# A change to a kernel

A Trainium2 kernel in raw Bass. Each change is traced through the code before it is run; then its result is given, and at the end why.

## The inputs

From the reference program:

~~~python
kernel_name = 'mk_seq_preln_d4_jaxref_r8_5b3041'
~~~

The reference program's inputs, by name, type and shape:

~~~text
L0_attn_x: float32 [4, 256, 512]
L0_attn_Wq: float32 [4096, 512]
L0_attn_Wk: float32 [1024, 512]
L0_attn_Wv: float32 [1024, 512]
L0_attn_Wo: float32 [512, 4096]
L0_ffn_router_w: float32 [4, 512]
L0_ffn_A: float32 [4, 16, 512]
L0_ffn_B: float32 [4, 512, 16]
L1_attn_wq: float32 [512, 512]
L1_attn_wk: float32 [512, 128]
L1_attn_wv: float32 [512, 128]
L1_attn_wo: float32 [512, 512]
L1_ffn_weight: float32 [512, 512]
L1_ffn_lora_A: float32 [8, 512, 16]
L1_ffn_lora_B: float32 [8, 16, 512]
L1_ffn_gw1: float32 [32, 512]
L1_ffn_gb1: float32 [32]
L1_ffn_ln_gamma: float32 [32]
L1_ffn_ln_beta: float32 [32]
L1_ffn_gw2: float32 [8, 32]
L1_ffn_gb2: float32 [8]
L2_attn_wq: float32 [512, 512]
L2_attn_wk: float32 [128, 512]
L2_attn_wv: float32 [128, 512]
L2_attn_wo: float32 [512, 512]
L2_ffn_w1: float32 [1376, 512]
L2_ffn_w3: float32 [1376, 512]
L2_ffn_w2: float32 [512, 1376]
L2_ffn_lora_A1: float32 [16, 512]
L2_ffn_lora_B1: float32 [1376, 16]
L2_ffn_lora_A3: float32 [16, 512]
L2_ffn_lora_B3: float32 [1376, 16]
L2_ffn_lora_A2: float32 [16, 1376]
L2_ffn_lora_B2: float32 [512, 16]
L3_attn_Wq: float32 [512, 512]
L3_attn_bq: float32 [512]
L3_attn_Wk: float32 [256, 512]
L3_attn_bk: float32 [256]
L3_attn_Wv: float32 [256, 512]
L3_attn_bv: float32 [256]
L3_ffn_gate_w: float32 [512, 8]
L3_ffn_up_w: float32 [512, 1024]
L3_ffn_down_w: float32 [1024, 512]
L3_ffn_fc1_w: float32 [512, 256]
L3_ffn_fc2_w: float32 [256, 512]
L3_ffn_expert_w: float32 [256, 256]
L3_ffn_ln_gamma: float32 [512]
L3_ffn_ln_beta: float32 [512]
~~~

## The kernel

This version passes the check below. Parts that the changes do not touch are left out, as marked.

~~~python
from contextlib import ExitStack
import concourse.bass as bass
from concourse import mybir
F32 = mybir.dt.float32
BF16 = mybir.dt.bfloat16
F32R = mybir.dt.float32r
ALU = mybir.AluOpType
ACT = mybir.ActivationFunctionType
AX = mybir.AxisListType
BATCH, SEQ, DIM = 4, 256, 512
P = 128
KC = DIM // P
QT = SEQ // P
TILES = BATCH * QT
# ... lines 15 to 20 left out
HEADS, HD = 32, 16
# ... lines 22 to 26 left out
E0, RANK = 4, 16
E1 = 8
# ... lines 29 to 34 left out
class Chain:
    def __init__(self, eng, sem, per_turn, before=0):
        self.eng, self.sem, self.per, self.before, self.k = eng, sem, per_turn, before, 0
    def start(self, turn):
        self.turn, self.k = turn, 0
    def link(self, ins):
        self.k += 1
        ins.then_inc(self.sem, 1)
        self.eng.wait_ge(self.sem, self.turn * self.per + (self.before + self.k))
    def end(self):
        assert self.k == self.per, (self.k, self.per)
def four_layers(nc, dram, out):
    with ExitStack() as stack:
        def sem(name):
            return stack.enter_context(nc.semaphore(name))
        def keep(name, shape, dtype=F32):
# ... lines 51 to 54 left out
        ident = keep("ident", [P, P])
# ... lines 56 to 63 left out
        top = [base]
        where = {}
        def place(name, shape, dtype=F32, at=None):
            size = 1
            for s in shape[1:]:
                size *= s
            size = (size * (2 if dtype == BF16 else 4) + 63) // 64 * 64
            if at is None:
                at = top[0]
                top[0] += size
            where[name] = at
            return nc.alloc_sbuf_tensor_at(name, shape, dtype, offset=at), at + size
        ps = stack.enter_context(nc.psum_tensor("ps", [P, 8, 512], F32))
# ... lines 77 to 79 left out
        normed = sem("normed")
        rstd_ready = sem("rstd_ready")
        var_ready = sem("var_ready")
        pool_norm_chain = sem("pool_norm_chain")
        flipped = sem("flipped")
        xT_ready = sem("xT_ready")
        residual = sem("residual")
        def updates(sub, b=0):
            return (G0 + sub - 1) * TILES + b * QT
        half_ready = sem("half_ready")
        def norm_stats(dve, sub, b):
            if sub == 0:
                dve.wait_ge(x_in[b], 16 * QT)
            else:
                dve.wait_ge(residual, updates(sub))
            for i in range(QT):
                nc.vector.bn_stats(stats[:, i, :], x[:, bass.ds(b * QT + i, 1), :].rearrange("p a d -> p (a d)"))
            dve.drain()
            for i in range(QT):
                nc.vector.bn_aggr(mean_var[:, i, :], stats[:, i, :]).then_inc(var_ready, 1)
        def norm_apply(dve, sub, b, xn):
            turn = sub * BATCH + b
            for i in range(QT):
                tile = x[:, bass.ds(b * QT + i, 1), :].rearrange("p a d -> p (a d)")
                dve.wait_ge(rstd_ready, turn * QT + (i + 1))
                nc.vector.tensor_scalar(xn[:, i, :], tile, mean_var[:, i, 0:1], rstd[:, i, :],
                                        ALU.subtract, ALU.mult).then_inc(normed, 1)
        def norm_vector(dve, sub, b, xn):
            norm_stats(dve, sub, b)
            norm_apply(dve, sub, b, xn)
# ... lines 110 to 116 left out
        def norm_tensor(pe, sub, b, xn, bank=0, step=1):
            turn = sub * BATCH + b
            for i in range(QT):
                pe.wait_ge(normed, turn * QT + (i + 1))
                for k in range(KC):
                    last = nc.tensor.transpose(ps[:, bank + i * step, k * P:(k + 1) * P], xn[:, i, k * P:(k + 1) * P], ident[:, :])
                last.then_inc(flipped, 1)
        def norm_scalar(act, sub, b, xT, bank=0, step=1):
            turn = sub * BATCH + b
            for i in range(QT):
                act.wait_ge(flipped, turn * QT + (i + 1))
                nc.scalar.activation(xT[:, :, i * P:(i + 1) * P], ps[:, bank + i * step, :].rearrange("p (k t) -> p k t", k=KC),
                                     ACT.Copy).then_inc(xT_ready, 1)
# ... lines 130 to 135 left out
        def split_xT(dve, sub, b, hi, lo, bank, ready, step=1):
# ... lines 137 to 141 left out
        def layer0_attention():
# ... lines 143 to 170 left out
            xn, end = place("l0_xn", [P, QT, DIM])
# ... lines 172 to 240 left out
                    load_groups(sp, "f0")
# ... lines 242 to 259 left out
                    def turn_of(p, more):
                        for n in range(HEADS0):
                            if n + 1 < HEADS0:
                                if (n + 1) % R0 == 0:
                                    add_rope(p, place_of(n + 1) - 1)
                                add_rope(p, place_of(n + 1))
                            s = n % 2
                            pool.wait_ge(sum_inverted, p * HEADS0 + (n + 1))
                            nc.gpsimd.tensor_tensor(prob[:, s, 0:P], prob[:, s, 0:P],
                                                    rowsum[:, s, 0:1].to_broadcast([P, P]), ALU.mult)
                            nc.gpsimd.tensor_tensor(prob[:, s, P:3 * P], prob[:, s, P:3 * P],
                                                    rowsum[:, s, 1:2].to_broadcast([P, 2 * P]), ALU.mult).then_inc(scaled, 1)
                        if more:
                            add_rope(p + 1, 0)
                            add_rope(p + 1, 1)
# ... lines 275 to 515 left out
        top[0] = LAYER0_END
        l0_ar, _ = place("l0_ar", [P, KC, E0 * RANK + E0])
        l0_b, _ = place("l0_b", [P, DIM])
        lower4, _ = place("lower4", [P, E0 * E0])
        top[0] = base
        l1_qkv, _ = place("l1_qkv", [P, KC, DIM + 2 * KV_HEADS[0] * HD])
        l1_wo, _ = place("l1_wo", [P, KC, DIM])
        l1_w, _ = place("l1_w", [P, KC, DIM])
        l1_ag, _ = place("l1_ag", [P, KC, E1 * RANK + 4 * E1])
        l1_b, _ = place("l1_b", [P, DIM])
        l1_gvec, _ = place("l1_gvec", [P, 3 * 4 * E1 + E1])
        l1_gw2, _ = place("l1_gw2", [4 * E1, E1])
        top[0] = base
        l2_w13, _ = place("l2_w13", [P, KC, 2 * HID2])
        l2_w2, _ = place("l2_w2", [P, HC2, DIM])
        l2_a13, _ = place("l2_a13", [P, KC, 96])
        l2_b13, _ = place("l2_b13", [96, HID2])
        l2_a2, _ = place("l2_a2", [P, HC2, RANK])
        l2_b2, _ = place("l2_b2", [96, DIM])
        after = top[0]
        top[0] = base
        l3_up, _ = place("l3_up", [P, KC, INT3])
        l3_down, _ = place("l3_down", [P, IC3, DIM])
        l3_fc1, _ = place("l3_fc1", [P, KC, LAT3 + E3])
        l3_expert, _ = place("l3_expert", [P, LC3, LAT3])
        l3_fc2, _ = place("l3_fc2", [P, LC3, DIM])
        l3_gb, behind3 = place("l3_gb", [P, 2 * DIM])
        top[0] = after
        l2_qkv, _ = place("l2_qkv", [P, KC, DIM + 2 * KV_HEADS[1] * HD])
        l2_wo, _ = place("l2_wo", [P, KC, DIM])
        rope, _ = place("rope", [P, QT, 2, HD])
        lower8, _ = place("lower8", [P, E1 * E1])
        work = top[0]
        l3_qkv, top[0] = place("l3_qkv", [P, KC, DIM + 2 * KV_HEADS[2] * HD], at=after)
        l3_bias, top[0] = place("l3_bias", [P, DIM + 2 * KV_HEADS[2] * HD], at=top[0])
# ... lines 551 to 575 left out
        def await_group(eng, group):
            eng.wait_ge(arrived[group], 16 * len(arriving[group]))
        top[0] = work
        xn, _ = place("xn", [P, QT, DIM])
        xT, _ = place("xT", [P, KC, SEQ])
        attn, _ = place("attn", [P, QT, DIM], at=where["xn"])
        aT, _ = place("aT", [P, KC, SEQ])
        oT, _ = place("oT", [P, UNITS, SEQ])
        SHIFT = STACK
        qsT, _ = place("qsT", [P, HEADS, SEQ], BF16)
        ksT, _ = place("ksT", [P, 16, SEQ], BF16)
        val, _ = place("val", [P, QT, 16, VPAD])
        vf, _ = place("vf", [P, QT, 256])
        negmaxT, _ = place("negmaxT", [96, SEQ], BF16)
        negmax, _ = place("negmax", [P, QT, 3, HEADS], BF16)
        rowmax, _ = place("rowmax", [P, QT, HEADS])
        maxrest, _ = place("maxrest", [P, QT, HEADS])
        rowrcp, _ = place("rowrcp", [P, QT, HEADS])
        qs, _ = place("qs", [P, QT, HEADS, STACK], BF16)
        ks, _ = place("ks", [P, QT, 16, STACK], BF16)
        probT, _ = place("probT", [P, 4, 3 * SEQ])
        qf, _ = place("qf", [P, QT, DIM])
        kf, _ = place("kf", [P, QT, 256])
        rot, _ = place("rot", [P, DIM + 256])
        rest, _ = place("rest", [P, DIM + 256])
# ... lines 601 to 629 left out
        def attention(a, sub, wqkv, wo, weights, bias, early_loads):
# ... lines 631 to 639 left out
            with nc.Block() as block:
# ... lines 641 to 648 left out
                def _(pool):
# ... lines 650 to 655 left out
                    def front(b):
                        norm_gpsimd(pool, sub, b)
                        turn = b + t0
                        for i in range(QT):
                            if rotary:
                                pool.wait_ge(rope_muled, turn * QT + (i + 1))
                                nc.gpsimd.tensor_tensor(qf[:, i, :], qf[:, i, :], rot[:, 0:DIM], ALU.add)
                                nc.gpsimd.tensor_tensor(kf[:, i, 0:kvd], kf[:, i, 0:kvd], rot[:, DIM:DIM + kvd],
                                                        ALU.add).then_inc(qk_float, 1)
# ... lines 665 to 669 left out
                            nc.gpsimd.tensor_tensor(restk, kf[:, i, 0:kvd].rearrange("p (h d) -> p h d", d=HD),
                                                    ks[:, i, 0:kv, HD:2 * HD], ALU.subtract).then_inc(rest_ready, 1)
                            pool.wait_ge(part_cut, turn * 6 + (3 * i + 2))
                            nc.gpsimd.tensor_tensor(restq, restq, qs[:, i, :, 3 * HD:4 * HD], ALU.subtract)
                            nc.gpsimd.tensor_tensor(restk, restk, ks[:, i, 0:kv, 2 * HD:3 * HD],
                                                    ALU.subtract).then_inc(rest_ready, 1)
# ... lines 676 to 679 left out
                def _(dve):
                    def front_rope(b, i):
# ... lines 682 to 699 left out
                        else:
                            nc.vector.tensor_tensor(qf[:, i, :], pq, l3_bias[:, 0:DIM], ALU.add)
                            nc.vector.tensor_tensor(vf[:, i, 0:kvd], ps[:, 7, kvd:2 * kvd], l3_bias[:, DIM + kvd:DIM + 2 * kvd],
                                                    ALU.add).then_inc(v_staged, 1)
                            nc.vector.tensor_tensor(kf[:, i, 0:kvd], pk, l3_bias[:, DIM:DIM + kvd], ALU.add).then_inc(qk_float, 1)
# ... lines 705 to 711 left out
                    def row_maxima(b, i, before=False):
                        turn = b + t0
                        for hg in range(UNITS):
# ... lines 715 to 720 left out
                            nc.vector.reduce_max(out_, s[:, :, :, 0:(i + 1) * P], AX.X).then_inc(maxed, 1)
                        dve.wait_ge(maxed, turn * (2 * UNITS) + (i + 1) * UNITS)
                        nc.vector.tensor_scalar(negmax[:, i, 0, :], rowmax[:, i, :], -1.0, None, ALU.mult).then_inc(max_chain, 1)
                        dve.wait_ge(max_chain, turn * (3 * QT) + (3 * i + 1))
                        nc.vector.scalar_tensor_tensor(maxrest[:, i, :], rowmax[:, i, :], -1.0, negmax[:, i, 0, :],
                                                       ALU.mult, ALU.subtract).then_inc(max_chain, 1)
# ... lines 727 to 729 left out
                        nc.vector.tensor_tensor(negmax[:, i, 2, :], maxrest[:, i, :], negmax[:, i, 1, :],
                                                ALU.subtract).then_inc(negmax_ready, 1)
# ... lines 732 to 734 left out
                    def divide(b, c):
                        turn = b + t0
                        half, i = c // 2, c % 2
# ... lines 738 to 740 left out
                        nc.vector.reciprocal(rcp, o[:, :, HD]).then_inc(rcp_chain, 1)
# ... lines 742 to 745 left out
                    def add_output(b, i):
                        turn = b + t0
                        tile = x[:, bass.ds(b * QT + i, 1), :].rearrange("p a d -> p (a d)")
                        if rotary:
                            dve.wait_ge(out_done, turn * QT + (i + 1))
                            nc.vector.tensor_tensor(tile, ps[:, 4 + i, :], tile, ALU.add).then_inc(residual, 1)
                        else:
                            dve.wait_ge(attn_ready, turn * 4 + 4)
                            view = tile.rearrange("p (g k d) -> p k g d", g=rep, d=HD)
                            nc.vector.tensor_tensor(view, view, attn[:, i, :].rearrange("p (k g d) -> p k g d", g=rep, d=HD),
                                                    ALU.add).then_inc(residual, 1)
# ... lines 757 to 784 left out
                    await_group(dve, "a1" if rotary else bias)
# ... lines 786 to 801 left out
                def _(act):
                    def stage_values(b, i):
                        if rotary:
                            act.wait_ge(rope_muled, (b + t0) * QT + (i + 1))
                            nc.scalar.activation(vf[:, i, 0:kvd], ps[:, 7, kvd:2 * kvd], ACT.Copy).then_inc(v_staged, 1)
                    def cut(b, i, part, pieces=(0, 1)):
# ... lines 808 to 821 left out
                        half = HEADS // 2
# ... lines 823 to 825 left out
                        if 1 in pieces:
                            nc.scalar.activation(k4[:, :, rows_k, :], k3.to_broadcast([P, kv, n, HD]), ACT.Copy).then_inc(part_cut, 1)
# ... lines 828 to 834 left out
                    def keep_values(b, last_turn):
# ... lines 836 to 838 left out
                        nc.scalar.activation(val[:, :, 0:kv, 0:HD], vf[:, :, 0:kvd].rearrange("p i (h d) -> p i h d", d=HD),
                                             ACT.Copy).then_inc(val_ready, 1)
                    def exps(b, e):
# ... lines 842 to 846 left out
                        nc.scalar.activation(probT[:, e % 4, :], ps[:, bank:bank + 2, :].rearrange("p a t -> p (a t)")[:, 0:3 * SEQ],
                                             ACT.Exp, scale=SCALES[a]).then_inc(exped, 1)
# ... lines 849 to 851 left out
                    def back(b, more):
# ... lines 853 to 871 left out
                        if rotary:
                            for i in range(QT):
                                act.wait_ge(attn_flipped, turn * QT + (i + 1))
                                nc.scalar.activation(aT[:, :, i * P:(i + 1) * P], ps[:, 6 + i, :].rearrange("p (k t) -> p k t", k=KC),
                                                     ACT.Copy).then_inc(aT_ready, 1)
# ... lines 877 to 887 left out
                def _(pe):
# ... lines 889 to 959 left out
                    def flip_output(b, c):
                        half, i = c // 2, c % 2
                        pe.wait_ge(oT_ready, (b + t0) * UNITS + 4 * (half + 1))
# ... lines 963 to 973 left out
                    def back(b, more, before):
                        turn = b + t0
                        for hg in range(UNITS):
                            score(b, 0, hg)
                            if hg == 1 and more:
                                if before:
                                    pe.wait_ge(aT_ready, turn * QT)
                                norm_tensor(pe, sub, b + 1, xn, 6)
                            if hg % 2 and before:
                                output_piece(b - 1, 0, hg // 2)
                        for hg in range(UNITS):
# ... lines 985 to 987 left out
                            if hg == 5:
                                if before:
                                    pe.wait_ge(residual, updates(sub, b - 1) + 1)
# ... lines 991 to 993 left out
                        if before:
                            pe.wait_ge(residual, updates(sub, b - 1) + 2)
# ... lines 996 to 1022 left out
                        if rotary:
                            for i in range(QT):
                                pe.wait_ge(attn_ready, turn * 4 + (3 + i))
                                for k in range(KC):
                                    last = nc.tensor.transpose(ps[:, 6 + i, k * P:(k + 1) * P], attn[:, i, k * P:(k + 1) * P], ident[:, :])
# ... lines 1028 to 1031 left out
                    await_group(pe, weights)
                    pe.wait_ge(val_set, 3 * a + 3)
                    norm_tensor(pe, sub, 0, xn, 6)
                    for i in range(QT):
                        project_q(0, i)
                        project_kv(0, i)
                    flip_stack(0, range(2 * SU))
                    pe.wait_ge(stackT_vector, su0 + SU)
                    pe.wait_ge(stackT_scalar, su0 + SU)
                    back(0, True, False)
                    with pe.Fori(1, BATCH - 1) as b:
                        back(b, True, rotary)
                    back(BATCH - 1, False, rotary)
                    if rotary:
                        for i in range(QT):
                            for k in range(KC):
                                output_piece(BATCH - 1, i, k)
        top[0] = work + QT * DIM * 4 + KC * SEQ * 4
        logits, _ = place("logits", [P, QT, E1])
# ... lines 1051 to 1063 stand in the diff
        topg, _ = place("topg", [P, TILES, 2])
        weighed, _ = place("weighed", [P, TILES, 2, E1])
        wexp, _ = place("wexp", [P, TILES, E1])
        counts, _ = place("counts", [P, 2 * E1])
        ones, _ = place("ones", [P, P])
        hid, _ = place("hid", [P, QT, 4 * E1])
        hidT, _ = place("hidT", [4 * E1, SEQ])
        hstats, _ = place("hstats", [P, QT, 6])
        hmv, _ = place("hmv", [P, QT, 2])
        hrstd, _ = place("hrstd", [P, QT, 1])
        gap, _ = place("gap", [P, QT, 2])
        parts = after + (DIM + 2 * KV_HEADS[2] * HD) * KC * 4
        top[0] = parts
        w13_hi, _ = place("w13_hi", [P, KC, 2 * HID2], F32R)
        w2_hi, _ = place("w2_hi", [P, HC2, DIM], F32R)
        a13_hi, _ = place("a13_hi", [P, KC, 96], F32R)
        a2_hi, _ = place("a2_hi", [P, HC2, RANK], F32R)
        b13_parts, _ = place("b13_parts", [96, HID2], F32R)
        w13_lo, w2_lo, a13_lo, a2_lo = (place(f"{n}_lo", shape, F32R, at=at)[0] for n, shape, at in (
            ("w13", [P, KC, 2 * HID2], where["l2_w13"]), ("w2", [P, HC2, DIM], where["l2_w2"]),
            ("a13", [P, KC, 96], where["l2_a13"]), ("a2", [P, HC2, RANK], where["l2_a2"])))
        xn2, _ = place("xn2", [P, QT, DIM])
        xT2_hi, _ = place("xT2_hi", [P, KC, SEQ], F32R)
        xT2_lo, _ = place("xT2_lo", [P, KC, SEQ], F32R)
        lowT, _ = place("lowT", [96, 2, SEQ], F32R)
        low2T, _ = place("low2T", [96, SEQ])
        lmask, _ = place("lmask", [96, 2])
        tanh_, _ = place("tanh_", [P, 2, SEQ])
        gate_, _ = place("gate_", [P, 2, SEQ])
        g_hi, _ = place("g_hi", [P, 4, SEQ], F32R)
        g_lo, _ = place("g_lo", [P, 4, SEQ], F32R)
        top[0] = behind3
        up_hi, _ = place("up_hi", [P, KC, INT3], F32R)
        down_hi, _ = place("down_hi", [P, IC3, DIM], F32R)
        fc1_hi, _ = place("fc1_hi", [P, KC, LAT3 + E3], F32R)
        expert_hi, _ = place("expert_hi", [P, LC3, LAT3], F32R)
        fc2_hi, _ = place("fc2_hi", [P, LC3, DIM], F32R)
        up_lo, down_lo, fc1_lo, expert_lo, fc2_lo = (place(f"{n}_lo", shape, F32R, at=at)[0] for n, shape, at in (
# ... lines 1102 to 1104 left out
        xn3, _ = place("xn3", [P, QT, DIM])
        xT3_hi, _ = place("xT3_hi", [P, KC, SEQ], F32R)
        xT3_lo, _ = place("xT3_lo", [P, KC, SEQ], F32R)
        lat_hi, _ = place("lat_hi", [P, LC3, SEQ], F32R)
        lat_lo, _ = place("lat_lo", [P, LC3, SEQ], F32R)
        exp_hi, _ = place("exp_hi", [P, LC3, SEQ], F32R)
        exp_lo, _ = place("exp_lo", [P, LC3, SEQ], F32R)
        logitsT, _ = place("logitsT", [E3, SEQ])
        logits3, _ = place("logits3", [P, QT, E3])
        top8, _ = place("top8", [P, QT, E3])
        routing, _ = place("routing", [P, QT])
        relu_, _ = place("relu_", [P, 2, SEQ])
        square, _ = place("square", [P, 2, SEQ])
        h_hi, _ = place("h_hi", [P, 4, SEQ], F32R)
        h_lo, _ = place("h_lo", [P, 4, SEQ], F32R)
        shared, _ = place("shared", [P, QT, DIM])
        ystats, _ = place("ystats", [P, QT, 6])
        ymv, _ = place("ymv", [P, QT, 2])
        yrstd, _ = place("yrstd", [P, QT, 1])
        tensors["lmask"] = lmask
        lo_ready = sem("xT_lo_ready")
        def each_turn(eng, turn_of):
            turn_of(0, True, True)
            with eng.Fori(1, BATCH - 1) as b:
                turn_of(b, False, True)
# ... lines 1130 to 1146 stand in the diff
        def each_but_last(eng, turn_of):
            with eng.Fori(0, BATCH - 1) as b:
                turn_of(b, True)
            turn_of(BATCH - 1, False)
        def layer0_feed_forward(sub):
            mid_done = sem("f0_mid_done")
            mid_kept = sem("f0_mid_kept")
            chain_sem = sem("f0_chain")
            shifted = sem("f0_shifted")
            exped0 = sem("f0_exped")
            gated = sem("f0_gated")
            mid_flipped = sem("f0_mid_flipped")
            midT_ready = sem("f0_midT_ready")
            done = sem("f0_done")
            EA = E0 * RANK
            with nc.Block() as block:
                @block.sync
                def _(sp):
                    load_groups(sp, "a1")
                @block.gpsimd
                def _(pool):
                    nc.gpsimd.memset(mid[:, :, :], 0.0).then_inc(val_set0, 1)
                    norm_gpsimd(pool, sub, 0)
                    with pool.Fori(1, BATCH) as b:
# ... lines 1171 to 1249 stand in the diff
            main_done = sem("f1_main_done")
            main_added = sem("f1_main_added")
            logits_kept = sem("f1_logits_kept")
            chain_sem = sem("f1_chain")
            hvar = sem("f1_hvar")
            pool_chain = sem("f1_pool_chain")
            hrstd_ready = sem("f1_hrstd_ready")
            hid_ready = sem("f1_hid_ready")
            hid_flipped = sem("f1_hid_flipped")
            hidT_ready = sem("f1_hidT_ready")
            logits_done = sem("f1_logits_done")
            gap_ready = sem("f1_gap_ready")
            gap_exped = sem("f1_gap_exped")
# ... lines 1263 to 1267 left out
            mid_flipped = sem("f1_mid_flipped")
            midT_ready = sem("f1_midT_ready")
            done = sem("f1_done")
            EA, HG = E1 * RANK, 4 * E1
            with nc.Block() as block:
                @block.gpsimd
                def _(pool):
                    nc.gpsimd.memset(ones[:, :], 1.0).then_inc(ones_set, 1)
                    def turn_of(b, more):
                        pool.wait_ge(hvar, b + 1)
                        nc.gpsimd.tensor_tensor(hrstd[:, :, 0], hmv[:, :, 1], eps[:, :].to_broadcast([P, QT]), ALU.add).then_inc(pool_chain, 1)
                        pool.wait_ge(pool_chain, b + 1)
                        nc.gpsimd.tensor_tensor(hrstd[:, :, 0], hrstd[:, :, 0], minus_half[:, :].to_broadcast([P, QT]),
                                                ALU.pow).then_inc(hrstd_ready, 1)
                        if more:
                            norm_gpsimd(pool, sub, b + 1)
                    norm_gpsimd(pool, sub, 0)
                    each_but_last(pool, turn_of)
                @block.vector
                def _(dve):
                    await_group(dve, "f1")
                    chain = Chain(dve, chain_sem, 14)
                    gb1, gamma, beta, gb2 = (l1_gvec[:, HG * j:HG * j + (HG if j < 3 else E1)] for j in range(4))
                    def turn_of(b, more):
                        chain.start(b)
                        dve.wait_ge(low_done, b + 1)
                        for i in range(QT):
                            nc.vector.tensor_tensor(hid[:, i, :], ps[:, 4 + i, EA:EA + HG], gb1, ALU.add)
# ... lines 1296 to 1302 left out
                        for i in range(QT):
                            last = nc.vector.tensor_copy(tmp1[:, bass.ds(b * QT + i, 1), :].rearrange("p a d -> p (a d)"), ps[:, 4 + i, 0:EA])
                        last.then_inc(low_kept, 1)
                        if more:
                            norm_stats(dve, sub, b + 1)
                        dve.wait_ge(hrstd_ready, b + 1)
                        for i in range(QT):
                            last = nc.vector.tensor_scalar(hid[:, i, :], hid[:, i, :], hmv[:, i, 0:1], hrstd[:, i, :],
                                                           ALU.subtract, ALU.mult)
                        chain.link(last)
                        chain.link(nc.vector.tensor_tensor(hid[:, :, :], hid[:, :, :], gamma.unsqueeze(1).to_broadcast([P, QT, HG]), ALU.mult))
                        chain.link(nc.vector.tensor_tensor(hid[:, :, :], hid[:, :, :], beta.unsqueeze(1).to_broadcast([P, QT, HG]), ALU.add))
                        nc.vector.tensor_scalar(hid[:, :, :], hid[:, :, :], 0.0, None, ALU.max).then_inc(hid_ready, 1)
                        if more:
                            norm_apply(dve, sub, b + 1, xn)
                        dve.wait_ge(main_done, b + 1)
                        for i in range(QT):
                            nc.vector.tensor_tensor(tile_of(b, i), ps[:, 2 + i, :], tile_of(b, i), ALU.add).then_inc(main_added, 1)
                        dve.wait_ge(logits_done, b + 1)
                        nc.vector.tensor_tensor(logits[:, :, :], ps[:, 7, 0:QT * E1].rearrange("p (i e) -> p i e", e=E1),
                                                gb2.unsqueeze(1).to_broadcast([P, QT, E1]), ALU.add).then_inc(logits_kept, 1)
                        dve.wait_ge(logits_kept, b + 1)
                        rank_experts(chain, E1, lower8)
                        pick = [chosen[:, bass.ds(b * QT, QT), c, :] for c in range(2)]
                        for c in range(2):
                            last = nc.vector.tensor_scalar(pick[c], ranks[:, :, :], float(c), None, ALU.is_equal)
# ... lines 1329 to 1333 left out
                        nc.vector.tensor_tensor(gap[:, :, 1], gap[:, :, 1], gap[:, :, 0], ALU.subtract).then_inc(gap_ready, 1)
# ... lines 1335 to 1342 left out
                    dve.wait_ge(main_added, TILES)
# ... lines 1344 to 1357 left out
                    nc.vector.tensor_tensor(t3, t3, wexp[:, :, :].rearrange("p t e -> p (t e)").unsqueeze(2)
                                            .to_broadcast([P, TILES * E1, RANK]), ALU.mult).then_inc(weighted, 1)
                    tail.k += 1
                    tail.end()
                    for T in range(TILES):
                        dve.wait_ge(done, T + 1)
                        nc.vector.tensor_tensor(x[:, T, :], ps[:, 4 + T % 4, :], x[:, T, :], ALU.add).then_inc(residual, 1)
                @block.scalar
                def _(act):
                    def turn_of(b, more):
                        act.wait_ge(hid_flipped, b + 1)
                        nc.scalar.activation(hidT[:, :], ps[0:HG, 6, 0:SEQ], ACT.Copy).then_inc(hidT_ready, 1)
                        if more:
                            norm_scalar(act, sub, b + 1, xT)
                        act.wait_ge(gap_ready, b + 1)
                        nc.scalar.activation(gap[:, :, 1], gap[:, :, 1], ACT.Exp).then_inc(gap_exped, 1)
                    norm_scalar(act, sub, 0, xT)
                    each_but_last(act, turn_of)
                    for half in range(2):
                        act.wait_ge(mid_flipped, half + 1)
                        nc.scalar.activation(midT1[:, 4 * half:4 * half + 4, :], ps[:, 1 + half, :].rearrange("p (t c) -> p t c", t=4),
                                             ACT.Copy).then_inc(midT_ready, 1)
                @block.tensor
                def _(pe):
                    await_group(pe, "f1")
# ... lines 1383 to 1389 left out
                    def turn_of(b, more, first=False):
                        pe.wait_ge(xT_ready, (b + sub * BATCH) * QT + QT)
                        if not first:
                            pe.wait_ge(low_kept, b)
                        times_x(b, l1_ag, 4).then_inc(low_done, 1)
                        if not first:
                            pe.wait_ge(main_added, b * QT)
                        times_x(b, l1_w, 2).then_inc(main_done, 1)
                        pe.wait_ge(hid_ready, b + 1)
                        for i in range(QT):
                            last = nc.tensor.transpose(ps[0:HG, 6, i * P:(i + 1) * P], hid[:, i, :], ident[:, :])
                        last.then_inc(hid_flipped, 1)
                        if more:
                            norm_tensor(pe, sub, b + 1, xn)
                        pe.wait_ge(hidT_ready, b + 1)
                        if not first:
                            pe.wait_ge(logits_kept, b)
                        for i in range(QT):
                            last = nc.tensor.matmul(ps[:, 7, i * E1:(i + 1) * E1], hidT[:, i * P:(i + 1) * P], l1_gw2[:, :], start=True, stop=True)
                        last.then_inc(logits_done, 1)
# ... lines 1410 to 1415 left out
                    pe.wait_ge(chain_sem, BATCH * 14)
# ... lines 1417 to 1419 left out
                    for half in range(2):
                        for T in range(4 * half, 4 * half + 4):
                            last = nc.tensor.transpose(ps[:, 1 + half, (T % 4) * P:(T % 4 + 1) * P], tmp1[:, T, :], ident[:, :])
                        last.then_inc(mid_flipped, 1)
                    for T in range(TILES):
                        pe.wait_ge(midT_ready, T // 4 + 1)
                        if T >= 4:
                            pe.wait_ge(residual, updates(sub) + T - 3)
                        nc.tensor.matmul(ps[:, 4 + T % 4, :], midT1[:, T, :], l1_b[:, :], start=True, stop=True).then_inc(done, 1)
        def layer2_feed_forward(sub):
# ... lines 1430 to 1443 left out
            done = sem("f2_done")
# ... lines 1445 to 1450 left out
            with nc.Block() as block:
# ... lines 1452 to 1458 left out
                    def turn_of(b, first, more):
                        for c in range(HC2):
                            r = rows(c)
                            pool.wait_ge(g_hi_ready, b * HC2 + (c + 1))
                            subtract_high(nc.gpsimd, g_lo[0:r, c % 4, :], gate_[0:r, c % 2, :], g_hi[0:r, c % 4, :]).then_inc(g_lo_ready, 1)
                            if more and c == 4:
                                norm_gpsimd(pool, sub, b + 1)
                    each_turn(pool, turn_of)
                @block.vector
                def _(dve):
# ... lines 1469 to 1475 left out
                    def turn_of(b, first, more):
# ... lines 1477 to 1481 left out
                        for c in range(HC2):
# ... lines 1483 to 1486 left out
                            nc.vector.scalar_tensor_tensor(tanh_[0:r, s, :], tanh_[0:r, s, :], 1.0, ps[0:r, bank, 0:SEQ],
                                                           ALU.add, ALU.mult).then_inc(half_done, 1)
# ... lines 1489 to 1491 left out
                            nc.vector.scalar_tensor_tensor(gate_[0:r, s, :], tanh_[0:r, s, :], 0.5, ps[0:r, bank, SEQ:2 * SEQ],
                                                           ALU.mult, ALU.mult).then_inc(g_ready, 1)
# ... lines 1494 to 1499 left out
                        dve.wait_ge(done, b + 1)
                        for i in range(QT):
                            nc.vector.tensor_tensor(tile_of(b, i), ps[:, i, :], tile_of(b, i), ALU.add).then_inc(residual, 1)
                    await_group(dve, "f2")
                    await_group(dve, "f2_mask")
# ... lines 1505 to 1514 left out
                def _(act):
                    def cut_chunk(c):
# ... lines 1517 to 1520 left out
                        nc.scalar.activation(w2_hi[0:r, c, :], l2_w2[0:r, c, :], ACT.Copy).then_inc(hi_cut, 1)
                    def high_gate(b, c):
# ... lines 1523 to 1526 left out
                        else:
                            act.wait_ge(residual, updates(sub, b))
                        nc.scalar.activation(g_hi[0:r, c % 4, :], gate_[0:r, c % 2, :], ACT.Copy).then_inc(g_hi_ready, 1)
                    def turn_of(b, first, more):
                        act.wait_ge(low_done, b + 1)
                        for j in range(2):
                            last = nc.scalar.activation(lowT[:, j, :], ps[0:96, 6, 0:SEQ], ACT.Copy, scale=lmask[:, j:j + 1])
                        last.then_inc(low_hi_ready, 1)
                        for c in range(HC2):
                            r, s, bank = rows(c), c % 2, 2 + c % 4
                            if first and c + AHEAD < HC2:
                                cut_chunk(c + AHEAD)
                            act.wait_ge(up_done, b * HC2 + (c + 1))
                            if not (first and c < 2):
                                act.wait_ge(g_ready, b * HC2 + (c - 1))
                            nc.scalar.activation(tanh_[0:r, s, :], ps[0:r, bank, 0:SEQ], ACT.Tanh, scale=0.5).then_inc(tanhed, 1)
                            if c >= 1:
                                high_gate(b, c - 1)
                        if more:
                            norm_scalar(act, sub, b + 1, xT2_hi, XBANK)
                        high_gate(b, HC2 - 1)
                        act.wait_ge(down_done, b * HC2 + HC2)
                        nc.scalar.activation(low2T[0:RANK, :], ps[0:RANK, 7, 0:SEQ], ACT.Copy, scale=2.0).then_inc(low2_ready, 1)
                    await_group(act, "f2")
                    await_group(act, "f2_mask")
                    act.wait_ge(zeroed, 1)
                    nc.scalar.activation(a13_hi[:, :, :], l2_a13[:, :, :], ACT.Copy)
                    nc.scalar.activation(b13_parts[:, :], l2_b13[:, :], ACT.Copy).then_inc(hi_cut, 1)
# ... lines 1555 to 1559 left out
                def _(pe):
                    def xT_parts(k):
                        return xT2_hi[:, k, :], xT2_lo[:, k, :]
                    def turn_of(b, first, more):
# ... lines 1564 to 1584 left out
                        def down(c):
                            r, s = rows(c), c % 4
                            pe.wait_ge(g_lo_ready, b * HC2 + (c + 1))
                            if c == 0:
                                pe.wait_ge(residual, updates(sub, b))
# ... lines 1590 to 1605 left out
                        last.then_inc(done, 1)
                    await_group(pe, "f2")
# ... lines 1608 to 1610 left out
        def layer3_feed_forward(sub):
# ... lines 1612 to 1629 left out
            chain_sem = sem("f3_chain")
# ... lines 1631 to 1641 left out
            with nc.Block() as block:
                @block.sync
                def _(sp):
                    with sp.Fori(0, BATCH) as b:
                        for i in range(QT):
                            sp.wait_ge(final, b * QT + (i + 1))
                            sp.dma_start(out[bass.ds(b * QT + i, 1), :, :].rearrange("a p d -> p (a d)"), tile_of(b, i)).then_inc(stored, 16)
                    sp.wait_ge(stored, 16 * TILES)
                @block.gpsimd
                def _(pool):
                    norm_gpsimd(pool, sub, 0)
                    def turn_of(b, first, more):
                        for c in range(IC3):
                            pool.wait_ge(relued, b * IC3 + (c + 1))
                            if not (first and c < 2):
                                pool.wait_ge(h_lo_ready, b * IC3 + (c - 1))
                            nc.gpsimd.tensor_tensor(square[:, c % 2, :], relu_[:, c % 2, :], relu_[:, c % 2, :], ALU.mult).then_inc(squared, 1)
                            if more and c == 4:
                                norm_gpsimd(pool, sub, b + 1)
                        pool.wait_ge(yvar, b + 1)
                        nc.gpsimd.tensor_tensor(yrstd[:, :, 0], ymv[:, :, 1], eps[:, :].to_broadcast([P, QT]), ALU.add).then_inc(pool_chain, 1)
                        pool.wait_ge(pool_chain, b + 1)
                        nc.gpsimd.tensor_tensor(yrstd[:, :, 0], yrstd[:, :, 0], minus_half[:, :].to_broadcast([P, QT]),
                                                ALU.pow).then_inc(yrstd_ready, 1)
# ... lines 1666 to 1755 left out
                    def turn_of(b, first, more):
                        act.wait_ge(lat_done, b + 1)
                        nc.scalar.activation(lat_hi[:, :, :], ps[:, 2, :].rearrange("p (m t) -> p m t", m=LC3), ACT.Copy).then_inc(lat_hi_ready, 1)
                        nc.scalar.activation(logitsT[:, :], ps[0:E3, 3, 0:SEQ], ACT.Copy).then_inc(logitsT_ready, 1)
                        act.wait_ge(expert_done, b + 1)
                        nc.scalar.activation(exp_hi[:, :, :], ps[:, 4, :].rearrange("p (m t) -> p m t", m=LC3), ACT.Copy).then_inc(exp_hi_ready, 1)
                        for c in range(IC3):
                            if first and c + AHEAD < IC3:
                                cut_chunk(c + AHEAD)
                            act.wait_ge(up_done, b * IC3 + (c + 1))
                            if not (first and c < 2):
                                act.wait_ge(squared, b * IC3 + (c - 1))
                            nc.scalar.activation(relu_[:, c % 2, :], ps[:, bank_of(c), 0:SEQ], ACT.Relu).then_inc(relued, 1)
                            if c >= 1:
                                high_square(b, first, c - 1)
                        if more:
                            norm_scalar(act, sub, b + 1, xT3_hi, *XBANK)
                        high_square(b, first, IC3 - 1)
                        act.wait_ge(down_done, b * IC3 + IC3)
                        if not first:
                            act.wait_ge(final, b * QT)
                        for i in range(QT):
                            nc.scalar.activation(shared[:, i, :], ps[:, i, :], ACT.Copy).then_inc(shared_kept, 1)
# ... lines 1779 to 1866 left out
def _tables():
# ... lines 1868 to 1893 left out
    for e in (4, 8):
        low = np.tril(np.ones((e, e), np.float32), -1).reshape(1, e * e)
# ... lines 1896 to 1958 left out
~~~

## The check

Each version is built for the chip and then run in the instruction-level simulator with its race detector on. The run must end, and the outputs must be finite and agree with the reference within bounds. A version can fail by a data race, a semaphore race, a deadlock, NaN or inf, wrong values, a read of memory that it has not written, or a refusal by the build. The simulator fills memory that was never written with NaN and refuses most reads of bytes that still belong to an earlier tile.

## Change 1, to the kernel above

~~~diff
--- before.py
+++ after.py
@@ -1051,13 +1051,14 @@
         beats, _ = place("beats", [P, QT, E1 * E1])
         ties, _ = place("ties", [P, QT, E1 * E1])
         ranks, _ = place("ranks", [P, QT, E1])
-        gates, _ = place("gates", [P, QT, E1])
-        top_logit, _ = place("top_logit", [P, QT])
-        gate_sum, _ = place("gate_sum", [P, QT])
-        mid, _ = place("mid", [P, QT, P])
-        raw_mid, _ = place("raw_mid", [P, QT, E0 * RANK])
-        midT, _ = place("midT", [P, SEQ])
         here = top[0]
+        logits0, beats0, ties0, ranks0, gates0 = (place(f"{name}0", [P, TILES, n])[0] for name, n in (
+            ("logits", E0), ("beats", E0 * E0), ("ties", E0 * E0), ("ranks", E0), ("gates", E0)))
+        top_logit, _ = place("top_logit", [P, TILES])
+        gate_sum, _ = place("gate_sum", [P, TILES])
+        mid, _ = place("mid", [P, TILES, P])
+        midT, _ = place("midT", [P, TILES, P])
+        top[0] = here
         tmp1, _ = place("tmp1", [P, TILES, E1 * RANK])
         midT1, _ = place("midT1", [P, TILES, P])
         chosen, _ = place("chosen", [P, TILES, 2, E1])
@@ -1130,17 +1131,18 @@
             turn_of(BATCH - 1, False, False)
         def tile_of(b, i):
             return x[:, bass.ds(b * QT + i, 1), :].rearrange("p a d -> p (a d)")
-        def rank_experts(chain, E, lower):
+        def rank_experts(chain, E, lower, logits=logits, beats=beats, ties=ties, ranks=ranks):
+            tiles = logits.shape[1]
             lg = logits[:, :, 0:E]
-            f = lg.unsqueeze(2).to_broadcast([P, QT, E, E])
-            e = lg.unsqueeze(3).to_broadcast([P, QT, E, E])
+            f = lg.unsqueeze(2).to_broadcast([P, tiles, E, E])
+            e = lg.unsqueeze(3).to_broadcast([P, tiles, E, E])
             bt = beats[:, :, 0:E * E].rearrange("p i (e f) -> p i e f", f=E)
             ti = ties[:, :, 0:E * E].rearrange("p i (e f) -> p i e f", f=E)
-            for i in range(QT):
+            for i in range(tiles):
                 nc.vector.tensor_tensor(bt[:, i], f[:, i], e[:, i], ALU.is_gt)
                 last = nc.vector.tensor_tensor(ti[:, i], f[:, i], e[:, i], ALU.is_equal)
             chain.link(last)
-            low = lower[:, :].unsqueeze(1).to_broadcast([P, QT, E * E])
+            low = lower[:, :].unsqueeze(1).to_broadcast([P, tiles, E * E])
             chain.link(nc.vector.tensor_tensor(ties[:, :, 0:E * E], ties[:, :, 0:E * E], low, ALU.mult))
             chain.link(nc.vector.tensor_tensor(beats[:, :, 0:E * E], beats[:, :, 0:E * E], ties[:, :, 0:E * E], ALU.add))
             chain.link(nc.vector.reduce_sum(ranks[:, :, 0:E], bt, AX.X))
@@ -1171,79 +1173,83 @@
                         norm_gpsimd(pool, sub, b)
                 @block.vector
                 def _(dve):
+                    def turn_of(b, more):
+                        if more:
+                            norm_stats(dve, sub, b + 1)
+                            dve.wait_ge(flipped, (b + sub * BATCH) * QT + QT)
+                            norm_apply(dve, sub, b + 1, xn)
+                        dve.wait_ge(mid_done, b + 1)
+                        nc.vector.tensor_copy(logits0[:, bass.ds(b * QT, QT), :], ps[:, 2:4, EA:EA + E0])
+                        nc.vector.tensor_copy(mid[:, bass.ds(b * QT, QT), 0:EA], ps[:, 2:4, 0:EA]).then_inc(mid_kept, 1)
                     await_group(dve, "f0")
                     dve.wait_ge(val_set0, 1)
-                    chain = Chain(dve, chain_sem, 11)
-                    def turn_of(b, more):
-                        chain.start(b)
-                        dve.wait_ge(mid_done, b + 1)
-                        lg, gt = logits[:, :, 0:E0], gates[:, :, 0:E0]
-                        chain.link(nc.vector.tensor_copy(lg, ps[:, 2:4, EA:EA + E0]))
-                        nc.vector.tensor_copy(raw_mid[:, :, :], ps[:, 2:4, 0:EA]).then_inc(mid_kept, 1)
-                        if more:
-                            norm_stats(dve, sub, b + 1)
-                        rank_experts(chain, E0, lower4)
-                        chain.link(nc.vector.tensor_scalar(ranks[:, :, 0:E0], ranks[:, :, 0:E0], 1.5, None, ALU.is_lt))
-                        chain.link(nc.vector.reduce_max(top_logit[:, :], lg, AX.X))
-                        nc.vector.tensor_tensor(gt, lg, top_logit[:, :].unsqueeze(2).to_broadcast([P, QT, E0]),
-                                                ALU.subtract).then_inc(shifted, 1)
-                        if more:
-                            norm_apply(dve, sub, b + 1, xn)
-                        dve.wait_ge(exped0, b + 1)
-                        chain.link(nc.vector.tensor_tensor(gt, gt, ranks[:, :, 0:E0], ALU.mult))
-                        chain.link(nc.vector.reduce_sum(gate_sum[:, :], gt, AX.X))
-                        chain.link(nc.vector.reciprocal(gate_sum[:, :], gate_sum[:, :]))
-                        chain.link(nc.vector.scalar_tensor_tensor(gt, gt, 4.0, gate_sum[:, :].unsqueeze(2).to_broadcast([P, QT, E0]),
-                                                                  ALU.mult, ALU.mult))
-                        for i in range(QT):
-                            last = nc.vector.tensor_tensor(mid[:, i, 0:EA].rearrange("p (e r) -> p e r", r=RANK),
-                                                           raw_mid[:, i, :].rearrange("p (e r) -> p e r", r=RANK),
-                                                           gt[:, i, :].unsqueeze(2).to_broadcast([P, E0, RANK]), ALU.mult)
-                        last.then_inc(gated, 1)
-                        chain.end()
-                        dve.wait_ge(done, b + 1)
-                        for i in range(QT):
-                            nc.vector.tensor_tensor(tile_of(b, i), ps[:, 6 + i, :], tile_of(b, i), ALU.add).then_inc(residual, 1)
                     norm_vector(dve, sub, 0, xn)
                     each_but_last(dve, turn_of)
+                    dve.wait_ge(mid_kept, BATCH)
+                    chain = Chain(dve, chain_sem, 9)
+                    chain.start(0)
+                    rank_experts(chain, E0, lower4, logits0, beats0, ties0, ranks0)
+                    chain.link(nc.vector.tensor_scalar(ranks0[:, :, :], ranks0[:, :, :], 1.5, None, ALU.is_lt))
+                    chain.link(nc.vector.reduce_max(top_logit[:, :], logits0[:, :, :], AX.X))
+                    nc.vector.tensor_tensor(gates0[:, :, :], logits0[:, :, :], top_logit[:, :].unsqueeze(2).to_broadcast([P, TILES, E0]),
+                                            ALU.subtract).then_inc(shifted, 1)
+                    dve.wait_ge(exped0, 1)
+                    chain.link(nc.vector.tensor_tensor(gates0[:, :, :], gates0[:, :, :], ranks0[:, :, :], ALU.mult))
+                    chain.link(nc.vector.reduce_sum(gate_sum[:, :], gates0[:, :, :], AX.X))
+                    chain.link(nc.vector.reciprocal(gate_sum[:, :], gate_sum[:, :]))
+                    chain.end()
+                    nc.vector.scalar_tensor_tensor(gates0[:, :, :], gates0[:, :, :], 4.0, gate_sum[:, :].unsqueeze(2).to_broadcast([P, TILES, E0]),
+                                                   ALU.mult, ALU.mult).then_inc(shifted, 1)
+                    dve.wait_ge(shifted, 2)
+                    for half in range(2):
+                        m3 = mid[:, 4 * half:4 * half + 4, 0:EA].rearrange("p t (e r) -> p t e r", r=RANK)
+                        for t in range(4):
+                            last = nc.vector.tensor_tensor(m3[:, t], m3[:, t], gates0[:, 4 * half + t, :].unsqueeze(2).to_broadcast([P, E0, RANK]),
+                                                           ALU.mult)
+                        last.then_inc(gated, 1)
+                    for T in range(TILES):
+                        dve.wait_ge(done, T + 1)
+                        nc.vector.tensor_tensor(x[:, T, :], ps[:, 4 + T % 4, :], x[:, T, :], ALU.add).then_inc(residual, 1)
                 @block.scalar
                 def _(act):
-                    def turn_of(b, more):
-                        act.wait_ge(shifted, b + 1)
-                        nc.scalar.activation(gates[:, :, 0:E0], gates[:, :, 0:E0], ACT.Exp).then_inc(exped0, 1)
-                        if more:
-                            norm_scalar(act, sub, b + 1, xT)
-                        act.wait_ge(mid_flipped, b + 1)
-                        nc.scalar.activation(midT[:, :], ps[:, 4, 0:SEQ], ACT.Copy).then_inc(midT_ready, 1)
                     norm_scalar(act, sub, 0, xT)
-                    each_but_last(act, turn_of)
+                    with act.Fori(1, BATCH) as b:
+                        norm_scalar(act, sub, b, xT)
+                    act.wait_ge(shifted, 1)
+                    nc.scalar.activation(gates0[:, :, :], gates0[:, :, :], ACT.Exp).then_inc(exped0, 1)
+                    for half in range(2):
+                        act.wait_ge(mid_flipped, half + 1)
+                        nc.scalar.activation(midT[:, 4 * half:4 * half + 4, :], ps[:, half, :].rearrange("p (t c) -> p t c", t=4),
+                                             ACT.Copy).then_inc(midT_ready, 1)
                 @block.tensor
                 def _(pe):
-                    await_group(pe, "f0")
-                    def route(b):
+                    def turn_of(b, more, first=False):
                         pe.wait_ge(xT_ready, (b + sub * BATCH) * QT + QT)
+                        if not first:
+                            pe.wait_ge(mid_kept, b)
                         for i in range(QT):
                             for k in range(KC):
                                 last = nc.tensor.matmul(ps[:, 2 + i, 0:EA + E0], xT[:, k, i * P:(i + 1) * P], l0_ar[:, k, :],
                                                         start=(k == 0), stop=(k == KC - 1))
                         last.then_inc(mid_done, 1)
-                    def turn_of(b, more):
                         if more:
                             norm_tensor(pe, sub, b + 1, xn)
-                            pe.wait_ge(mid_kept, b + 1)
-                            route(b + 1)
-                        pe.wait_ge(gated, b + 1)
-                        for i in range(QT):
-                            last = nc.tensor.transpose(ps[:, 4, i * P:(i + 1) * P], mid[:, i, :], ident[:, :])
+                    await_group(pe, "f0")
+                    norm_tensor(pe, sub, 0, xn)
+                    turn_of(0, True, True)
+                    with pe.Fori(1, BATCH - 1) as b:
+                        turn_of(b, True)
+                    turn_of(BATCH - 1, False)
+                    for half in range(2):
+                        pe.wait_ge(gated, half + 1)
+                        for T in range(4 * half, 4 * half + 4):
+                            last = nc.tensor.transpose(ps[:, half, (T % 4) * P:(T % 4 + 1) * P], mid[:, T, :], ident[:, :])
                         last.then_inc(mid_flipped, 1)
-                        pe.wait_ge(midT_ready, b + 1)
-                        pe.wait_ge(residual, updates(sub, b))
-                        for i in range(QT):
-                            last = nc.tensor.matmul(ps[:, 6 + i, :], midT[:, i * P:(i + 1) * P], l0_b[:, :], start=True, stop=True)
-                        last.then_inc(done, 1)
-                    norm_tensor(pe, sub, 0, xn)
-                    route(0)
-                    each_but_last(pe, turn_of)
+                    for T in range(TILES):
+                        pe.wait_ge(midT_ready, T // 4 + 1)
+                        if T >= 4:
+                            pe.wait_ge(residual, updates(sub) + T - 3)
+                        nc.tensor.matmul(ps[:, 4 + T % 4, :], midT[:, T, :], l0_b[:, :], start=True, stop=True).then_inc(done, 1)
         def layer1_feed_forward(sub):
             low_done = sem("f1_low_done")
             low_kept = sem("f1_low_kept")
~~~

### Trace

1. Hunks in order.
   - Placement: `gates`, `raw_mid` and the small `mid`/`midT` go. `logits0 … gates0`, `top_logit`, `gate_sum`, `mid` and `midT`, all over TILES = 8, start at `here`, then `top[0] = here` puts `tmp1` and its followers on the same bytes.
   - `rank_experts`: takes its four tensors as defaults and its tile count from `logits.shape[1]`.
   - Layer 0 DVE: each turn only norms and copies out `ps[:, 2:4]`. Ranking, gating and residual adds run once at the end, with a Chain of 9.
   - ACT: four norms, one Exp, two half copies.
   - PE: route per turn in banks 2 and 3, final transposes in banks 0 and 1, outputs in banks 4 to 7.

2. Placement sizes. `logits0` 8*4*4 = 128, `beats0` and `ties0` 512 each, `ranks0` and `gates0` 128 each, `top_logit` and `gate_sum` 64 each (rounded), `mid` and `midT` 4096 each: 9728 bytes from `here`, against 2752 for the removed layer 0 buffers. `here` is work + 8192 + 64 + 512 + 512 + 64 = work + 9344, so the end is work + 19072. Can this meet `l0_ar`, `l0_b` or `lower4`, live at LAYER0_END? The value of LAYER0_END is left out, so this place cannot be closed from print.

3. Does `tmp1` on top of `logits0` or `mid` hurt? Every printed use of `tmp1`, `midT1`, `chosen`, `hid` and `gap` lies in `layer1_feed_forward`; the layer 0 tensors are used in the layer 0 block. These are separate `nc.Block()`s with an attention between them whose buffers already cover this range. No lifetime is shared. No printed line still reads `gates` or `raw_mid`; lines 1329-1333 and 1344-1357 are left out.

4. Shapes in `rank_experts`. For layer 0 `tiles` = 8 and E = 4: `f[:, i]` is [P,4,4], `bt[:, i]` the same, `low` [P,8,16], and `reduce_sum` takes [P,8,4,4] to [P,8,4]. For layer 1 the defaults give `tiles` = 2 and E1 = 8 as before. `lower4` is [P,16]. All agree.

5. Chain count. `rank_experts` makes 4 links; `is_lt` is 5, `reduce_max` 6, the mult 7, `reduce_sum` 8, `reciprocal` 9. `chain.end()` sees 9 = 9. Each link waits for its own instruction's completion, which supplies the wait the Trainium skill's Vector engine page demands for a same-engine read after write.

6. Reads outside the chain. Does `rank_experts` read `logits0` after the copies landed? `dve.wait_ge(mid_kept, BATCH)` waits for the `mid` copy of turn 3, issued after the `logits0` copy on the strict FIFO Vector queue. The subtract increments `shifted` to 1; ACT waits 1, exponentiates, and increments `exped0`; DVE waits `exped0` 1. The final scale raises `shifted` to 2, and `dve.wait_ge(shifted, 2)` precedes the use of `gates0` on `mid`. The second increment happens only after `exped0`, hence after ACT's wait was met, so no wait has two possible sources.

7. Turn 0, DVE: `norm_vector(0)`, then `norm_stats(1)`, then `flipped` at (0 + sub*4)*2 + 2, then `norm_apply(1)`, then `mid_done` 1. PE: `norm_tensor(0)` raises `flipped` to exactly that; ACT fills `xT`; PE routes 0, raises `mid_done` to 1, then waits for `normed` of batch 1, which DVE supplies before its own `mid_done` wait. No cycle.
   Turn 1: DVE waits for `flipped` of batch 1, raised by PE inside turn 0. PE waits `mid_kept` 1, raised at the end of DVE turn 0.
   Turn 3: PE waits `mid_kept` 3 and DVE waits `mid_done` 4; neither norms again. Pool serves batches 0 to 3, one each. The counts close.

8. Write-after-read in the loop. `xn` for b+1 is guarded by the new `flipped` wait, which covers both tiles' transposes of b. `mean_var` and `rstd`: `norm_stats(b+1)` drains DVE before `bn_aggr`, so `norm_apply(b)` has finished, and the pool starts only after `var_ready`. `xT`: ACT's write of b+1 waits for `flipped`, whose transposes follow route(b) on PE, and the skill's TensorE page says MATMULs start and complete in program order. Banks 0 and 1: `norm_tensor(b+1)` comes after PE's `xT_ready` wait for b, so ACT has finished reading. Banks 2 and 3: `pe.wait_ge(mid_kept, b)` protects both DVE copies, the uncounted one being earlier in the queue.

9. Is `mid` fully written? The pool memsets all of [P,8,128]; DVE waits `val_set0` before any copy. Columns 64 to 127 stay zero for all eight tiles, and columns 0 to 63 get copies at `bass.ds(b*QT, QT)` for tiles 0-1, 2-3, 4-5 and 6-7. The transposes wait on `gated`, which follows DVE's memset wait and so carries that order to PE.

10. Tail. Half 0 multiplies tiles 0 to 3 and raises `gated` to 1; PE transposes into bank 0 while DVE works on different tiles. PE passed `xT_ready` of the last batch, so ACT no longer reads the norm data in banks 0 and 1. ACT copies bank 0 after `mid_flipped` 1 while PE may write bank 1: different banks. `midT` tile T waits `midT_ready` T//4 + 1: T = 3 wants 1, T = 4 wants 2. At T = 4 PE also wants `residual` at updates(sub) + 1, the add that read bank 4; at T = 7, + 4, the add that read bank 7. DVE adds T after `done` T + 1. `residual` gains eight, as the following updates() values expect.

11. Values. Each token still has exp(logit − max) masked by rank < 1.5, normalised and multiplied by 4, then applied to its raw `mid`. `norm_stats` reads `x` for all batches before any tail add, and the batches are disjoint. `m3[:, t]` is [P,4,16], matching `gates0[:, 4*half + t, :]` broadcast over 16. Operand engines are legal: Pool touches only SBUF, and DVE copies have one PSUM input.

12. Weighing. No printed line yields a race, a stuck wait, a bad shape or a wrong value. The riskiest new access is `norm_apply(b+1)` rewriting `xn` before the turn's route, and `dve.wait_ge(flipped, (b + sub * BATCH) * QT + QT)` closes it. The residual doubt is the enlarged `mid`/`midT` reach against the unseen LAYER0_END. The forecast is a pass.

Verdict before the run: it passes the check (chance of passing: 84 in 100).

### Result

The version passed the check.

## Why change 1 passed

A near version failed with a data race:

~~~text
RaceCondition: Single-core race (core 0)
WRITE(xn_77) without proper synchronization with prior op READ(xn_77) which is PE instruction #4257, but this WRITE is only synchronized with PE instructions through #4256.
Prior Instruction I-6364 :  PE Matmult wait:S[normed]>=9 out=[dt.float32@ps_set:[[4096, 128], [1, 128]]] in=[dt.float32@ident_set:[[128, 128], [1, 128]], dt.float32@xn_77_set:[[1024, 128], [1, 128]]] start_tensor_calc=True stop_tensor_calc=True is_transpose=True tile_size=(128, 128) tile_position=(0, 0) 
[cut]
~~~

From that version to this one:

~~~diff
--- before.py
+++ after.py
@@ -1176,5 +1176,7 @@
                     def turn_of(b, more):
                         if more:
-                            norm_vector(dve, sub, b + 1, xn)
+                            norm_stats(dve, sub, b + 1)
+                            dve.wait_ge(flipped, (b + sub * BATCH) * QT + QT)
+                            norm_apply(dve, sub, b + 1, xn)
                         dve.wait_ge(mid_done, b + 1)
                         nc.vector.tensor_copy(logits0[:, bass.ds(b * QT, QT), :], ps[:, 2:4, EA:EA + E0])
~~~

The easiest place to break is the rewrite of `xn`. In the earlier kernel `norm_apply(dve, sub, b + 1, xn)` stood after `dve.wait_ge(mid_done, b + 1)`. `mid_done` follows the route, the route waits for `xT_ready`, and that follows `flipped`, so the transposes of batch b had read `xn`. The change moves the norm ahead of the `mid_done` wait and loses that protection. The added `dve.wait_ge(flipped, (b + sub * BATCH) * QT + QT)` restores it: `flipped` is raised by the last transpose of each tile, and the value covers both tiles of batch b.

The near version calls `norm_vector` with no such wait. `rstd_ready`, the only wait inside `norm_apply`, says nothing about PE. Its message names a PE transpose reading `xn_77` behind `S[normed]>=9`. With sub 1, batch 0, tile 0, `turn * QT + (i + 1)` is 4*2 + 1 = 9, so the read is the first transpose of batch 0. The writer is not named; likely it is the `tensor_scalar` of `norm_apply` for batch 1.

The deciding rule, from the message, is that a write needs a wait covering the earlier read on another engine. The new wait makes no cycle: batch 0 is transposed before PE's turn 0, and each later batch inside the PE turn before.

The trace in hindsight. The forecast was right. Step 8 decided it: it named the `flipped` wait as the guard for `xn` and said it covers both tiles' transposes; the near run shows the race that is left when that wait is missing. Step 7 rightly showed that the wait makes no cycle.

Recounted: 9728 bytes new, 2752 removed, end at work + 19072; nine chain links; `residual` waits of +1 at T = 4 and +4 at T = 7.

Step 2 left LAYER0_END open because its line is not printed; the pass settles that doubt for the simulator run. Step 3 likewise could not see some layer 1 lines. Step 7's pool count rests partly on `norm_gpsimd`, whose body is left out. What the chip does was not run.

To carry over. When a change moves a producer ahead of a wait, list which reads on other engines that wait also covered, and check that a wait with the right count still stands before the buffer is rewritten.
